# A change to a kernel

A Trainium2 kernel in raw Bass. Each change is traced through the code before it is run; then its result is given, and at the end why.

## The inputs

From the reference program:

~~~python
kernel_name = 'mk_metaformer_d1_conv_nchw128_r2_7d71d3'
_drawn_inputs = setup_inputs
def setup_inputs(seed: int=0):
    np.random.seed(seed)
    _w = jnp.asarray
    def _rec_inputs():
        import jax
        import jax.numpy as jnp
        _gk = jax.random.key(seed)
        x = 7.22e-05 + 1 * jax.random.normal(jax.random.fold_in(_gk, 1), (16, 64, 32, 32), jnp.float32)
        return x
    x = _rec_inputs()
    def _L0_conv_setup():
        import jax, jax.numpy as jnp
        import numpy as np
        from jax import lax
        def _conv2d_nchw(x, w, pad_h):
            return lax.conv_general_dilated(x, w, window_strides=(1, 1), padding=((pad_h, pad_h), (0, 0)), dimension_numbers=('NCHW', 'OIHW', 'NCHW'))
        key = jax.random.key(seed)
        ks = jax.random.split(key, 7)
        B, C, S, W = (16, 64, 32, 32)
        NH = 64
        return {'image': jax.random.normal(ks[0], (B, C, S, W), dtype=jnp.float32), 'w_itos': jax.random.normal(ks[1], (4 * NH, C, 3, 1), dtype=jnp.float32) * 0.05, 'b_itos': jax.random.normal(ks[2], (4 * NH,), dtype=jnp.float32) * 0.05, 'w_stos': jax.random.normal(ks[3], (4 * NH, NH, 3, 1), dtype=jnp.float32) * 0.05, 'b_stos': jax.random.normal(ks[4], (4 * NH,), dtype=jnp.float32) * 0.05, 'h0': jax.random.normal(ks[5], (NH, W, 1), dtype=jnp.float32), 'c0': jax.random.normal(ks[6], (NH, W, 1), dtype=jnp.float32)}
    _L0_conv_all = _L0_conv_setup()
    _L0_conv_in = {k: v for k, v in _L0_conv_all.items() if k in ('w_itos', 'b_itos', 'w_stos', 'b_stos', 'h0', 'c0')}
    del _L0_conv_all
    def _L0_ffn_setup():
        import jax, jax.numpy as jnp
        import numpy as np
        B, S, D, E, H, O, K = (256, 1024, 64, 32, 256, 64, 8)
        key = jax.random.key(seed)
        k0, k1, k2, k3 = jax.random.split(key, 4)
        x = jax.random.normal(k0, (B, S, D), dtype=jnp.float32)
        gate_w = jax.random.normal(k1, (E, D), dtype=jnp.float32) * (1.0 / np.sqrt(D))
        gate_b = jnp.zeros((E,), dtype=jnp.float32)
        weight1 = jax.random.uniform(k2, (E, D + 1, H), dtype=jnp.float32, minval=-1.0, maxval=1.0) * (1.0 / np.sqrt(D + 1))
        weight2 = jax.random.uniform(k3, (E, H + 1, O), dtype=jnp.float32, minval=-1.0, maxval=1.0) * (1.0 / np.sqrt(H + 1))
        return {'x': x, 'gate_w': gate_w, 'gate_b': gate_b, 'weight1': weight1, 'weight2': weight2}
    _L0_ffn_all = _L0_ffn_setup()
    _L0_ffn_in = {k: v for k, v in _L0_ffn_all.items() if k in ('gate_w', 'gate_b', 'weight1', 'weight2')}
    del _L0_ffn_all
    return {'x': x, 'L0_conv_w_itos': _L0_conv_in['w_itos'], 'L0_conv_b_itos': _L0_conv_in['b_itos'], 'L0_conv_w_stos': _L0_conv_in['w_stos'], 'L0_conv_b_stos': _L0_conv_in['b_stos'], 'L0_conv_h0': _L0_conv_in['h0'], 'L0_conv_c0': _L0_conv_in['c0'], 'L0_ffn_gate_w': _L0_ffn_in['gate_w'], 'L0_ffn_gate_b': _L0_ffn_in['gate_b'], 'L0_ffn_weight1': _L0_ffn_in['weight1'], 'L0_ffn_weight2': _L0_ffn_in['weight2']}
def setup_inputs(seed=0):
    import zlib
    import numpy as np
    out = dict(_drawn_inputs(seed))
    spreads = {'L0_ffn_gate_b': (0.0, 0.1)}
    factors = {'L0_conv_b_stos': 3.137,
     'L0_ffn_gate_w': 8.0,
     'L0_ffn_weight1': 8.0,
     'L0_ffn_weight2': 8.0}
    for name, (base, spread) in spreads.items():
        noise = np.random.default_rng([zlib.crc32(name.encode()), seed]).standard_normal(out[name].shape)
        drawn = base * np.exp(spread * noise) if base else spread * noise
        out[name] = jnp.asarray(drawn.astype(out[name].dtype))
    for name, factor in factors.items():
        out[name] = (out[name] * factor).astype(out[name].dtype)
    return out
~~~

## The kernel

This version passes the check below. Parts that the changes do not touch are left out, as marked.

~~~python
from contextlib import ExitStack
import concourse.bass as bass
from concourse import mybir
F32 = mybir.dt.float32
F16 = mybir.dt.float16
ACT = mybir.ActivationFunctionType
ALU = mybir.AluOpType
AX = mybir.AxisListType
B, C, S, W = 16, 64, 32, 32
E, K, H = 32, 8, 256
NB = B // 2
COLS = NB * W
RT = 4
TOK = RT * W
NT = S // RT
NG = NB // 2
QUAD = 4
GATES = 4 * C
GATE_ORDER = (3, 2, 0, 1)
PAD = W + 2
W_STACKS = ((1, 0, 0), (1, 1, 1), (1, 2, 2), (1, 0, 1), (0, 0, 0), (0, 1, 1), (0, 0, 1))
H_PARTS, H_PAIR, X_PARTS, X_PAIR = (0, 1, 2), 3, (4, 5), 6
H_STACKS, X_STACKS = range(4), range(4, 7)
EPS_CONV, EPS_FFN = 1e-6, 1e-5
YS = 4
DMA = 16
BN = 6
X_LOADS = ((0, 1), (1, 2), (2, 4), (4, 8))
AHEAD = 3
class Tile:
    def __init__(self, n, half, par):
        self.n, self.half, self.par = n, half, par
    def shift(self, d):
        p = self.par + d
        return Tile(self.n + d, self.half + p // 2, p % 2)
def known(v):
    return isinstance(v, int)
def wait(eng, sem, value):
    if not known(value) or value > 0:
        eng.wait_ge(sem, value)
def metaformer(nc, x, w_itos, b_itos, w_stos, b_stos, h0, c0, gate_w, gate_b, w1, w2, out, scratch0, scratch1):
    ctx = ExitStack()
    with ctx:
        def sb(name, shape, dt=F32):
            return ctx.enter_context(nc.sbuf_tensor(name, shape, dt))
        def sem(name):
            return ctx.enter_context(nc.semaphore(name))
# ... lines 48 to 87 left out
        xtok = sb("xtok", [128, NT, B, C])
        st1 = sb("st1", [128, B, BN])
        v1 = sb("v1", [128, 4, B])
        r1 = sb("r1", [128, B])
        r1t = sb("r1t", [B, TOK])
        rbf = sb("rbf", [128, NG, TOK])
        lgr = sb("lgr", [128, NG, TOK])
        lg = sb("lg", [128, NG, NT, TOK])
        top = sb("top", [128, NG, K])
        top_e = sb("top_e", [128, NG, K])
        gb_max = sb("gb_max", [128, NG])
        gb_sub = sb("gb_sub", [128, NG])
        esum = sb("esum", [128, NG])
        rsum = sb("rsum", [128, NG])
        pooled = sg_o[:, :].rearrange("p (g c) -> p g c", c=C)
# ... lines 103 to 106 left out
        unpicked = [tail_room[:, NT * TOK * g:NT * TOK * g + NT * TOK] for g in range(NG)]
# ... lines 108 to 116 left out
        psum = [ctx.enter_context(nc.psum_tensor(f"ps{i}", [128, 512], F32)) for i in range(8)]
        ps_of, ps_ig = psum[0:2], psum[2:4]
        ps_t = psum[4:6]
        ps_lg, ps_r = psum[6], psum[7]
        PICK_BANKS = psum[4:6] + psum[0:2]
        HID_BANKS = psum[0:2] + psum[4:6]
        HT_BANKS = psum[2:4] + psum[6:8]
        OT_BANKS = (psum[1], psum[4])
        OB_BANK = psum[5]
        Y_BANKS = psum[6:8] + psum[2:4] + psum[0:2] + psum[4:6]
# ... lines 127 to 180 left out
        s_ft = sem("s_ft")
        s_xtok = sem("s_xtok")
        s_bn1 = sem("s_bn1")
        s_fin1 = sem("s_fin1")
        s_r1 = sem("s_r1")
        s_xts = sem("s_xts")
        s_rb1 = sem("s_rb1")
        s_r1t = sem("s_r1t")
        s_r1c = sem("s_r1c")
        s_scr1 = sem("s_scr1")
        s_rbf = sem("s_rbf")
        s_lg = sem("s_lg")
        s_lgm = sem("s_lgm")
        s_lgm7 = sem("s_lgm7")
        s_top = sem("s_top")
        s_sub = sem("s_sub")
        s_exp = sem("s_exp")
        s_tope = sem("s_tope")
        s_unp = sem("s_unp")
        s_pick = [sem(f"s_pick{g}") for g in range(NG)]
        s_pt = sem("s_pt")
        s_ptm = sem("s_ptm")
        s_pool = sem("s_pool")
        s_pe = sem("s_pe")
# ... lines 205 to 221 left out
        NSTK = 4
        def half(h):
            return slice(C * h, C * h + C)
        def hi_rows(h):
            return slice(C * h, C * h + C)
        def lo_rows(h):
            return slice(C * (1 - h), C * (1 - h) + C)
        block = ctx.enter_context(nc.Block())
        @block.sync
        def _(q):
            def load_x_in(t):
                q.wait_ge(s_p0t, 2 * t.n)
                for h in range(2):
                    q.dma_start(x_in[half(h), :, :], x_cm[h, :, :, bass.ds(t.n * TOK, TOK)]).then_inc(s_xin, DMA)
            def store_r0(t):
                q.wait_ge(s_r0c, t.n)
                q.dma_start(scratch0[t.par], r0t[:, t.par, :]).then_inc(s_scr0, DMA)
            def spread_r0(t):
                q.wait_ge(s_scr0, DMA * t.n)
                for h in range(2):
                    q.dma_start(rb[half(h), :, :], scratch0[t.par].rearrange("(b h) t -> h b t", h=2)[h]
                                .partition_broadcast(C)).then_inc(s_rb, DMA)
            def stack_x(t):
                for h in (1, 0):
                    q.wait_ge(s_xhi[h], t.n + 1)
                    hi = x_parts[t.par][h][hi_rows(h), :, :]
                    pair = x_pair[t.par][h]
                    q.dma_start(pair[0:C, 1:RT, :], hi[:, 0:RT - 1, :]).then_inc(s_stk, DMA)
                    q.dma_start(pair[C:2 * C, :, :], hi).then_inc(s_stk, DMA)
                for h in range(2):
                    q.dma_start(x_pair[1 - t.par][h][0:C, 0:1, :], x_parts[t.par][h][hi_rows(h), RT - 1:RT, :]) \
                        .then_inc(s_below, DMA)
            def spread_r1(t):
                q.wait_ge(s_r1c, t.n + 1)
                q.dma_start(scratch1[:, :], r1t[:, :]).then_inc(s_scr1, DMA)
                q.wait_ge(s_scr1, DMA * (t.n + 1))
                r_g = scratch1.rearrange("(g q) t -> q g t", q=QUAD)
                for k in range(QUAD):
                    q.dma_start(rbf[E * k:E * k + E, :, :], r_g[k].partition_broadcast(E)).then_inc(s_rbf, DMA)
            def keep_x1(t):
                q.wait_ge(s_x1, RT * (t.n + 1))
                q.dma_start(xc[:, :, bass.ds(t.n, 1), :], x1t[:, t.par, :, :].unsqueeze(2)).then_inc(s_x1f, DMA)
            def phase(t, first=False, left=AHEAD):
                if not first and left >= AHEAD:
                    load_x_in(t.shift(AHEAD))
                if not first:
                    keep_x1(t.shift(-1))
                if left > 0:
                    stack_x(t.shift(1))
                if left > 1:
                    store_r0(t.shift(2))
                    spread_r0(t.shift(2))
                if not first:
                    spread_r1(t.shift(-1))
            t0, t7 = Tile(0, 0, 0), Tile(NT - 1, (NT - 1) // 2, 1)
            def load_x(k):
                a, b = X_LOADS[k]
                for h in range(2):
                    q.dma_start(xc[half(h), :, a:b, :], x_cm[h, :, :, a * TOK:b * TOK]
                                .rearrange("c b (n t) -> c b n t", t=TOK)).then_inc(s_x[k], DMA)
# ... lines 282 to 325 left out
        def _(p):
# ... lines 327 to 340 left out
            def rsqrt0(t):
                p.wait_ge(s_fin0, 5 * (t.n + 1))
                if known(t.n) and t.n == 2:
                    p.wait_ge(s_xs, 2)
                elif not known(t.n) or t.n > 2:
                    p.wait_ge(s_r0t, t.n - 2)
                p.tensor_tensor(r0[:, t.par, :], v0[:, t.par, 1, :], pow_exp[:, :], ALU.pow).then_inc(s_r0, 1)
            def rsqrt1(t):
                p.wait_ge(s_fin1, 5 * (t.n + 1))
                p.tensor_tensor(r1[:, :], v1[:, 1, :], pow_exp[:, :], ALU.pow).then_inc(s_r1, 1)
            def scale_tokens(t):
                p.wait_ge(s_r1, t.n + 1)
                here = xtok[:, bass.ds(t.n, 1), :, :].rearrange("p t b c -> p (t b) c")
                p.tensor_tensor(here, here, r1[:, :].unsqueeze(2).to_broadcast([128, B, C]), ALU.mult) \
                    .then_inc(s_xts, 1)
            def residual(t, i):
                n = RT * t.n + i
                p.wait_ge(s_h32, n + 1)
                rows = slice(W * i, W * i + W)
                p.tensor_tensor(x1t[:, t.par, :, rows].unsqueeze(2), xc[:, :, bass.ds(t.n, 1), rows],
                                h32[:, i % 2, :].rearrange("p (b w) -> p b w", w=W).unsqueeze(2), ALU.add) \
                    .then_inc(s_x1, 1)
            def scale_logits(t):
                p.wait_ge(s_lgr, t.n + 1)
                p.wait_ge(s_rbf, QUAD * DMA * (t.n + 1))
                p.tensor_tensor(lg[:, :, bass.ds(t.n, 1), :], lgr[:, :, :].unsqueeze(2), rbf[:, :, :].unsqueeze(2),
                                ALU.mult).then_inc(s_lgm, 1)
            def scale_rows(t, before):
                p.wait_ge(s_rb, 2 * DMA * t.n)
                for h in range(2):
                    p.wait_ge(s_xlo[h], t.n)
                p.tensor_tensor(xr[:, :, :, :],
                                xc[:, :, 1:, :][:, :, bass.ds(before, 1), :]
                                .rearrange("p b n (s w) -> p (n s) b w", w=W),
                                rb[:, :, :].rearrange("p b (s w) -> p s b w", w=W), ALU.mult).then_inc(s_xr, 1)
            def lo_of_x(t):
                p.wait_ge(s_xhi[0], t.n + 1)
                p.tensor_tensor(x_parts[t.par][0][lo_rows(0), :, :],
                                xr[half(0), :, :, :].rearrange("p s b w -> p s (b w)"),
                                x_parts[t.par][0][hi_rows(0), :, :], ALU.subtract).then_inc(s_xlo[0], 1)
            def phase(t, first=False, left=AHEAD):
                if not first:
                    residual(t, 0)
                if left > 0:
                    scale_rows(t.shift(1), t.n)
                if left > 1:
                    rsqrt0(t.shift(2))
                if first:
                    residual(t, 0)
                residual(t, 1)
                if not first:
                    rsqrt1(t.shift(-1))
                if left > 0:
                    if first:
                        p.wait_ge(s_x1, 2)
                    else:
                        p.wait_ge(s_r1, t.n)
                    lo_of_x(t.shift(1))
                    p.wait_ge(s_xlo[0], t.n + 2)
                residual(t, 2)
                if not first:
                    scale_tokens(t.shift(-1))
                residual(t, 3)
                if not first:
                    p.wait_ge(s_x1f, DMA * t.n)
                    scale_logits(t.shift(-1))
# ... lines 407 to 420 left out
                t = Tile(2 * k + 1, k, 1)
                phase(t)
                phase(t.shift(1))
            for left in (2, 1, 0):
                phase(t7.shift(-left), left=left)
            rsqrt1(t7)
            scale_tokens(t7)
            for g in range(NG - 1):
                p.wait_ge(s_unp, g + 1)
                tokens = lg[:, g, :, :].rearrange("p t k -> p (t k)")
                p.tensor_tensor(tokens, tokens, unpicked[g], ALU.subtract).then_inc(s_pick[g], 1)
        @block.scalar
        def _(a):
            def hi_of_x0():
                for h in (1, 0):
                    for k in range(2):
                        a.wait_ge(s_xst, k + 1)
                        ins = a.activation(x_parts[0][h][hi_rows(h), :, 4 * W * k:4 * W * k + 4 * W]
                                           .rearrange("p s (b w) -> p s b w", w=W),
                                           ps_t[k][half(h), :].rearrange("p (b s w) -> p s b w", s=RT, w=W), ACT.Copy)
                    ins.then_inc(s_xhi[h], 1)
            def hi_of_x(t):
                a.wait_ge(s_conv, RT * t.n - 3)
                for h in (1, 0):
                    a.wait_ge(s_xr, t.n)
                    a.activation(x_parts[t.par][h][hi_rows(h), :, :],
                                 xr[half(h), :, :, :].rearrange("p s b w -> p s (b w)"), ACT.Copy).then_inc(s_xhi[h], 1)
            def hi_part(n, slot, par):
                for h in range(2):
                    a.activation(h_stk[par][h][hi_rows(h), :, 1:W + 1],
                                 h32[half(h), slot, :].rearrange("p (b w) -> p b w", w=W), ACT.Copy) \
                        .then_inc(s_hhi, 1)
            def step(t, i, between=None):
                n, par = RT * t.n + i, i % 2
                a.wait_ge(s_gof, n + 1)
                wait(a, s_h32, n)
                a.activation(sg_o[:, :], ps_of[par][:, 0:COLS], ACT.Sigmoid, bias=bias[:, 3:4]).then_inc(s_so, 1)
                wait(a, s_cell, n)
                a.activation(sg_f[:, :], ps_of[par][:, COLS:2 * COLS], ACT.Sigmoid, bias=bias[:, 2:3]) \
                    .then_inc(s_sf, 1)
                a.wait_ge(s_h32, n + 1)
                hi_part(n, par, 1 - par)
                if between:
                    keep_tokens(between)
                a.wait_ge(s_gig, n + 1)
                a.activation(sg_i[:, :], ps_ig[par][:, 0:COLS], ACT.Sigmoid, bias=bias[:, 0:1]).then_inc(s_ig, 1)
                a.activation(th_g[:, :], ps_ig[par][:, COLS:2 * COLS], ACT.Tanh, bias=bias[:, 1:2]) \
                    .then_inc(s_ig, 1)
            def keep_tokens(t):
                for k in range(2):
                    a.wait_ge(s_ft, 2 * t.n + k + 1)
                    a.activation(xtok[:, bass.ds(t.n, 1), 8 * k:8 * k + 8, :].rearrange("p t b c -> p t (b c)"),
                                 ps_t[k][:, :].unsqueeze(1), ACT.Copy).then_inc(s_xtok, 1)
            def keep_r0t(t):
                a.wait_ge(s_r0t, t.n)
                if not known(t.n) or t.n > 2:
                    a.wait_ge(s_scr0, DMA * (t.n - 2))
                a.activation(r0t[:, t.par, :], ps_r[0:B, 0:TOK], ACT.Copy).then_inc(s_r0c, 1)
            def keep_r1t(t):
                a.wait_ge(s_r1t, t.n + 1)
                a.activation(r1t[:, :], ps_r[0:B, 0:TOK], ACT.Copy).then_inc(s_r1c, 1)
            def keep_logits(t):
                a.wait_ge(s_lg, t.n + 1)
                a.activation(lgr[:, :, :].rearrange("p g t -> p (g t)"), ps_lg[:, :], ACT.Copy).then_inc(s_lgr, 1)
            def phase(t, first=False, left=AHEAD):
                step(t, 0, between=None if first else t.shift(-1))
                if left > 0:
                    hi_of_x(t.shift(1))
                step(t, 1)
                if left > 1:
                    keep_r0t(t.shift(2))
                step(t, 2)
                if not first:
                    keep_r1t(t.shift(-1))
                    keep_logits(t.shift(-1))
                step(t, 3)
            t0, t7 = Tile(0, 0, 0), Tile(NT - 1, (NT - 1) // 2, 1)
            a.wait_ge(s_mask, QUAD * QUAD)
            a.activation(pmean[:, :], mask[:, :], ACT.Sigmoid).then_inc(s_warm, 1)
            a.wait_ge(s_wld, 4 * DMA)
            for n in H_STACKS:
                for d, tap in enumerate(W_STACKS[n][1:]):
                    a.activation(w_stack[:, :, n, C * d:C * d + C], w_rows[:, :, 1, tap:3 * C:3], ACT.Copy) \
                        .then_inc(s_whs, 1)
            def hi_of_weights(n):
                a.wait_ge(s_wt, min(n // 2 * 2 + 2, len(W_STACKS)))
                a.activation(w_hi[:, n, :], psum[n // 2][:, GATES * (n % 2):GATES * (n % 2) + GATES], ACT.Copy) \
                    .then_inc(s_whi, 1)
# ... lines 509 to 521 left out
            with a.Fori(0, (NT - 4) // 2) as k:
                t = Tile(2 * k + 1, k, 1)
                phase(t)
                phase(t.shift(1))
            for left in (2, 1, 0):
                phase(t7.shift(-left), left=left)
            keep_tokens(t7)
            a.wait_ge(s_lgm, NT - 1)
            keep_logits(t7)
            def exponentials(g):
                a.wait_ge(s_sub, 2 * g + 2)
                tokens = lg[:, g, :, :].rearrange("p t k -> p (t k)")
                a.activation(tokens, tokens, ACT.Exp, bias=gb_sub[:, g:g + 1], accum_out=esum[:, g:g + 1]) \
                    .then_inc(s_exp, 1)
                a.activation(top_e[:, g, :], top[:, g, :], ACT.Exp, bias=gb_sub[:, g:g + 1]).then_inc(s_exp, 1)
            def keep_picks(g):
                if g == 0:
                    a.wait_ge(s_x1f, DMA * NT)
                if g > 1:
                    a.wait_ge(s_pool, g - 1)
                for k in range(2):
                    a.wait_ge(s_pt, 2 * g + k + 1)
                    a.activation(pick_t[:, g % 2, 4 * k:4 * k + 4, :].rearrange("p t e -> p (t e)"),
                                 PICK_BANKS[2 * (g % 2) + k][:, :], ACT.Copy).then_inc(s_ptm, 1)
# ... lines 546 to 560 left out
            a.wait_ge(s_oi, 1)
            a.activation(o_img[:, :], psum[0][:, :], ACT.Copy).then_inc(s_oie, 1)
        @block.vector
        def _(v):
            def variances(t, st, var, s_bn, count, s_fin, eps):
                v.wait_ge(s_bn, count)
                v.tensor_tensor(var[:, 0, :], st[:, :, 1], st[:, :, 4], ALU.subtract).then_inc(s_fin, 1)
                v.tensor_scalar(var[:, 1, :], st[:, :, 2], 1.0 / C, eps, ALU.mult, ALU.add).then_inc(s_fin, 1)
                v.wait_ge(s_fin, 5 * t.n + 2)
                v.scalar_tensor_tensor(var[:, 2, :], var[:, 0, :], 0.25, var[:, 0, :], ALU.mult, ALU.mult) \
                    .then_inc(s_fin, 1)
                v.scalar_tensor_tensor(var[:, 3, :], st[:, :, 5], 1.0 / C, var[:, 1, :], ALU.mult, ALU.add) \
                    .then_inc(s_fin, 1)
                v.wait_ge(s_fin, 5 * t.n + 4)
                v.tensor_tensor(var[:, 1, :], var[:, 2, :], var[:, 3, :], ALU.add).then_inc(s_fin, 1)
            def stats0(t, banks, k):
                if k == 0 and (not known(t.n) or t.n > 1):
                    v.wait_ge(s_r0, t.n - 1)
                v.wait_ge(s_p0t, 2 * t.n + k + 1)
                for b in range(8):
                    ins = v.bn_stats(st0[:, t.par, 8 * k + b, :], banks[k][:, C * b:C * b + C])
                ins.then_inc(s_bn0, 1)
            def variances0(t):
                variances(t, st0[:, t.par, :, :], v0[:, t.par, :, :], s_bn0, 2 * t.n + 2, s_fin0, EPS_CONV)
            def scale_tokens0():
                v.wait_ge(s_r0, 1)
                for k in range(2):
                    v.tensor_tensor(xtok[:, 0, 8 * k:8 * k + 8, :], ps_t[k][:, :].rearrange("p (b c) -> p b c", c=C),
                                    r0[:, 0, 8 * k:8 * k + 8].unsqueeze(2).to_broadcast([128, 8, C]), ALU.mult) \
                        .then_inc(s_xs, 1)
            def lo_of_x0():
                for h in (1, 0):
                    v.wait_ge(s_xhi[h], 1)
                    for k in range(2):
                        cols = slice(4 * W * k, 4 * W * k + 4 * W)
                        ins = v.tensor_tensor(x_parts[0][h][lo_rows(h), :, cols].rearrange("p s (b w) -> p s b w", w=W),
                                              ps_t[k][half(h), :].rearrange("p (b s w) -> p s b w", s=RT, w=W),
                                              x_parts[0][h][hi_rows(h), :, cols]
                                              .rearrange("p s (b w) -> p s b w", w=W), ALU.subtract)
                    ins.then_inc(s_xlo[h], 1)
            def lo_of_x(t):
                v.wait_ge(s_xhi[1], t.n + 1)
                v.tensor_tensor(x_parts[t.par][1][lo_rows(1), :, :],
                                xr[half(1), :, :, :].rearrange("p s b w -> p s (b w)"),
                                x_parts[t.par][1][hi_rows(1), :, :], ALU.subtract).then_inc(s_xlo[1], 1)
            def lo_part(n, slot, par):
                for h in range(2):
                    v.wait_ge(s_hhi, 2 * (n + 1) + h + 1)
                    v.tensor_tensor(h_stk[par][h][lo_rows(h), :, 1:W + 1],
                                    h32[half(h), slot, :].rearrange("p (b w) -> p b w", w=W),
                                    h_stk[par][h][hi_rows(h), :, 1:W + 1], ALU.subtract).then_inc(s_hlo, 1)
                for h in range(2):
                    hi = h_stk[par][h][hi_rows(h), :, 1:W + 1]
                    v.tensor_copy(h_pair[par][h][0:C, :, 1:W + 1], hi).then_inc(s_hpair, 1)
                    v.tensor_copy(h_pair[par][h][C:2 * C, :, 0:W], hi).then_inc(s_hpair, 1)
            def step(t, i):
                n, par = RT * t.n + i, i % 2
                v.wait_ge(s_so, n + 1)
                wait(v, s_cell, n)
                if not (known(t.n) and n < 2):
                    v.wait_ge(s_x1, n - 1)
                v.tensor_tensor(h32[:, par, :], cell[:, par, :], sg_o[:, :], ALU.mult).then_inc(s_h32, 1)
                lo_part(n, par, 1 - par)
                v.wait_ge(s_sf, n + 1)
                v.tensor_tensor(fc[:, :], sg_f[:, :], cell[:, par, :], ALU.mult).then_inc(s_prod, 1)
                v.wait_ge(s_ig, 2 * n + 2)
                v.tensor_tensor(ig[:, :], sg_i[:, :], th_g[:, :], ALU.mult).then_inc(s_prod, 1)
                v.wait_ge(s_prod, 2 * n + 2)
                v.tensor_tensor(cell[:, 1 - par, :], fc[:, :], ig[:, :], ALU.add).then_inc(s_cell, 1)
            def stats1(t):
                v.wait_ge(s_xtok, 2 * t.n + 2)
                for b in range(B):
                    ins = v.bn_stats(st1[:, b, :], xtok[:, bass.ds(t.n, 1), b, :].rearrange("p t c -> p (t c)"))
                ins.then_inc(s_bn1, 1)
            def variances1(t):
                variances(t, st1, v1, s_bn1, t.n + 1, s_fin1, EPS_FFN)
            def phase(t, first=False, left=AHEAD):
                ahead = t.shift(AHEAD)
                for i in range(RT):
                    step(t, i)
                    if i == 0 and first:
                        center_gate()
                    if i == 2 and first:
                        keep_gate()
                    if i == 0 and not first:
                        stats1(t.shift(-1))
                    if i == 1 and not first:
                        variances1(t.shift(-1))
                    if i == 1 and left > 0:
                        lo_of_x(t.shift(1))
                    if i == 2 and left >= AHEAD:
                        stats0(ahead, ps_t, 0)
                    if i == 3 and left >= AHEAD:
                        stats0(ahead, ps_t, 1)
                        variances0(ahead)
# ... lines 656 to 668 left out
            v.wait_ge(s_wstep, 2)
            v.tensor_scalar(w_mean[:, :, :], w_mean[:, :, :], 1.0 / C, None, ALU.mult).then_inc(s_wstep, 1)
            v.wait_ge(s_wstep, 3)
            for n in X_STACKS:
# ... lines 673 to 676 left out
            def lo_of_weights(n):
                v.wait_ge(s_whi, min(n // 2 * 2 + 2, len(W_STACKS)))
                v.tensor_tensor(w_lo[:, n, :], psum[n // 2][:, GATES * (n % 2):GATES * (n % 2) + GATES],
                                w_hi[:, n, :], ALU.subtract).then_inc(s_wlo, 1)
            v.wait_ge(s_init, 4 * DMA)
            lo_part(-1, 1, 0)
# ... lines 683 to 690 left out
            def center_gate():
                v.wait_ge(s_wld2, (2 + QUAD + 1) * DMA)
                v.tensor_reduce(gw_mean[:, :], gw_rows[:, :], AX.X, ALU.add).then_inc(s_gws, 1)
                v.wait_ge(s_gws, 1)
                v.tensor_scalar(gw_mean[:, :], gw_mean[:, :], 1.0 / C, None, ALU.mult).then_inc(s_gws, 1)
                v.wait_ge(s_gws, 2)
                for h in range(2):
                    blk = gw_rows[E * h:E * h + E, C * h:C * h + C]
                    v.tensor_scalar(blk, blk, gw_mean[E * h:E * h + E, :], None, ALU.subtract).then_inc(s_gws, 1)
            def keep_gate():
                v.wait_ge(s_gwt, 1)
                v.tensor_copy(gw[:, :], ps_lg[:, 256:256 + 2 * E]).then_inc(s_gwc, 1)
                v.tensor_copy(b2[:, :], ps_lg[0:C, 384:384 + E]).then_inc(s_gwc, 1)
            phase(t0, first=True)
            with v.Fori(0, (NT - 4) // 2) as k:
                t = Tile(2 * k + 1, k, 1)
                phase(t)
                phase(t.shift(1))
            for left in (2, 1, 0):
                phase(t7.shift(-left), left=left)
            stats1(t7)
            variances1(t7)
            def tokens(g):
                return lg[:, g, :, :].rearrange("p t k -> p (t k)")
            def best(g):
                v.max(top[:, g, :], tokens(g)).then_inc(s_top, 1)
                v.wait_ge(s_top, g + 1)
                v.tensor_tensor(gb_max[:, g:g + 1], top[:, g, 0:1], gbias[:, :], ALU.add).then_inc(s_sub, 1)
                v.wait_ge(s_sub, 2 * g + 1)
                v.tensor_tensor(gb_sub[:, g:g + 1], gbias[:, :], gb_max[:, g:g + 1], ALU.subtract).then_inc(s_sub, 1)
            def pick(g):
                v.wait_ge(s_exp, 2 * g + 2)
                v.match_replace(unpicked[g], top_e[:, g, :], tokens(g), 0.0).then_inc(s_unp, 1)
                v.reciprocal(rsum[:, g:g + 1], esum[:, g:g + 1]).then_inc(s_rsum, 1)
            v.wait_ge(s_lgr, NT)
            v.wait_ge(s_rb1, 1)
            v.tensor_tensor(lg[:, :, NT - 1, :], lgr[:, :, :], psum[0][:, :].rearrange("p (g t) -> p g t", t=TOK),
                            ALU.mult).then_inc(s_lgm7, 1)
            v.wait_ge(s_lgm7, 1)
            v.wait_ge(s_lgm, NT - 1)
            best(0)
            best(1)
            pick(0)
            best(2)
            pick(1)
            best(3)
            pick(2)
            pick(3)
            v.wait_ge(s_unp, NG)
            v.tensor_tensor(tokens(NG - 1), tokens(NG - 1), unpicked[NG - 1], ALU.subtract).then_inc(s_pick[NG - 1], 1)
            v.wait_ge(s_pool, NG)
            v.wait_ge(s_rsum, NG)
            v.tensor_tensor(pooled[:, :, :], psum[2][:, 0:NG * C].rearrange("p (g c) -> p g c", c=C),
                            rsum[:, :].unsqueeze(2).to_broadcast([128, NG, C]), ALU.mult).then_inc(s_pe, 1)
            v.wait_ge(s_mask, QUAD * QUAD)
            v.tensor_tensor(rmask[:, :, :], rsum[:, :].unsqueeze(2).to_broadcast([128, NG, QUAD]),
                            mask[:, :].unsqueeze(1).to_broadcast([128, NG, QUAD]), ALU.mult).then_inc(s_rsum, 1)
            v.wait_ge(s_pe, 1)
            v.tensor_reduce(pmean[:, :], pooled[:, :, :], AX.X, ALU.add).then_inc(s_pe, 1)
            v.wait_ge(s_pe, 2)
            v.scalar_tensor_tensor(pooled[:, :, :], pmean[:, :].unsqueeze(2).to_broadcast([128, NG, C]), -1.0 / C,
                                   pooled[:, :, :], ALU.mult, ALU.add).then_inc(s_pe, 1)
            for k in range(4):
                v.wait_ge(s_ht, k + 1)
                v.tensor_copy(hid_t[:, 2 * k:2 * k + 2, :, :].rearrange("p q k j -> p (q k j)"), HT_BANKS[k][:, :]) \
                    .then_inc(s_hte, 1)
            for m in range(2):
                v.wait_ge(s_o, m + 1)
                v.tensor_tensor(o_t[:, :, B * m:B * m + B].rearrange("p i (q j) -> p i q j", j=QUAD),
                                OT_BANKS[m][0:C, :].rearrange("p (q j i) -> p i q j", q=4, j=QUAD)[:, 0:B, :, :],
                                b2[:, B * m:B * m + B].rearrange("p (q j) -> p q j", j=QUAD).unsqueeze(1)
                                .to_broadcast([C, B, 4, QUAD]), ALU.add).then_inc(s_oe, 1)
            v.wait_ge(s_ot, 1)
            v.wait_ge(s_rsum, NG + 1)
            for g in range(NG):
                v.tensor_tensor(o_blk[:, g, :, :], OB_BANK[:, C * g:C * g + C].unsqueeze(1).to_broadcast([128, QUAD, C]),
                                rmask[:, g, :].unsqueeze(2).to_broadcast([128, QUAD, C]), ALU.mult).then_inc(s_ob, 1)
            for n in range(2 * NB):
                b, k = n // 2, n % 2
# ... lines 770 to 772 left out
                v.tensor_tensor(y[:, b % YS, 512 * k:512 * k + 512], Y_BANKS[n % 8][:, :],
                                xc[:, b, 4 * k:4 * k + 4, :].rearrange("p t k -> p (t k)"), ALU.add).then_inc(s_ye, 1)
        @block.tensor
        def _(pe):
            def turn(out_, in_, rows):
                return pe.transpose(out_, in_, ident[0:rows, 0:rows])
            def conv_rows(t, i):
                n, par = RT * t.n + i, i % 2
                if i == 0:
                    pe.wait_ge(s_stk, DMA * NSTK * (t.n + 1))
                    if not known(t.n) or t.n > 0:
                        pe.wait_ge(s_below, 2 * DMA * t.n)
                    for h in range(2):
                        pe.wait_ge(s_xlo[h], t.n + 1)
                if not (known(t.n) and n < 2):
                    pe.wait_ge(s_ig, 2 * (n - 1))
                for gate in range(4):
                    bank = (ps_of, ps_ig)[gate // 2][par]
                    cols = slice(COLS * (gate % 2), COLS * (gate % 2) + COLS)
                    gate_w = slice(C * GATE_ORDER[gate], C * GATE_ORDER[gate] + C)
                    above = x_parts[1 - t.par if i == 0 else t.par]
                    for m, (w, stack, row) in enumerate(((w_hi[:, X_PARTS[0], gate_w], above, (i - 1) % RT),
                                                         (w_hi[:, X_PARTS[1], gate_w], x_parts[t.par], i),
                                                         (w_lo[:, X_PAIR, gate_w], x_pair[t.par], i))):
                        for h in range(2):
                            ins = pe.matmul(bank[half(h), cols], w, stack[h][:, row, :],
                                            start=gate % 2 == 0 and m == 0, stop=False)
                ins.then_inc(s_conv, 1)
            def conv_state(t, i, between=None):
                n, par = RT * t.n + i, i % 2
                pe.wait_ge(s_hlo, 2 * n + 2)
                for pair in range(2):
                    bank = (ps_of, ps_ig)[pair][par]
                    for m, (w, stack, tap) in enumerate([(w_hi, h_stk, 0), (w_hi, h_stk, 1), (w_hi, h_stk, 2),
                                                         (w_lo, h_stk, 2), (w_lo, h_pair, 0)]):
                        n_stack = H_PAIR if m == 4 else H_PARTS[tap]
                        if m == 4 and pair == 0:
                            pe.wait_ge(s_hpair, 4 * n + 4)
                        for gate in (2 * pair, 2 * pair + 1):
                            cols = slice(COLS * (gate % 2), COLS * (gate % 2) + COLS)
                            for h in range(2):
                                ins = pe.matmul(bank[half(h), cols], w[:, n_stack, C * GATE_ORDER[gate]:][:, 0:C],
                                                stack[par][h][:, :, tap:tap + W], start=False,
                                                stop=m == 4 and gate % 2 == 1)
                    ins.then_inc((s_gof, s_gig)[pair], 1)
                    if pair == 0 and between:
                        turn_x1(*between)
            def turn_in(banks, image):
                for k in range(2):
                    for b in range(4):
                        ins = turn(banks[k][:, 128 * b:128 * b + 128], image(4 * k + b), 128)
                    ins.then_inc(s_p0t, 1)
            def turn_r0(t):
                pe.wait_ge(s_r0, t.n + 1)
                turn(ps_r[0:B, 0:TOK], r0[:, t.par, :], 128).then_inc(s_r0t, 1)
            def turn_x1(t, stats):
                pe.wait_ge(s_x1, RT * (t.n + 1))
                for k in range(2):
                    if k == 1:
                        pe.wait_ge(s_bn0, stats)
                    for b in range(4):
                        ins = turn(ps_t[k][:, 128 * b:128 * b + 128], x1t[:, t.par, 4 * k + b, :], 128)
                    ins.then_inc(s_ft, 1)
            def logits(t):
                for g in range(NG):
                    for j in range(2):
                        ins = pe.matmul(ps_lg[C * j:C * j + C, TOK * g:TOK * g + TOK], gw[:, :],
                                        x1t[:, t.par, 2 * g + j, :], start=g == 0, stop=g == NG - 1)
                ins.then_inc(s_lg, 1)
            def turn_r1(t):
                pe.wait_ge(s_r1, t.n + 1)
                turn(ps_r[0:B, 0:TOK], r1[:, :], 128).then_inc(s_r1t, 1)
            def phase(t, first=False, left=AHEAD):
                for i in range(RT):
                    conv_state(t, i, between=None if first or i else (t.shift(-1), 2 * NT if left < 2 else 2 * t.n + 6))
                    if i == 2 and left >= AHEAD:
                        if first:
                            pe.wait_ge(s_bn0, 2 * AHEAD)
                            turn_in(ps_t, lambda b: xc[:, b, AHEAD, :])
                        else:
                            pe.wait_ge(s_xtok, 2 * t.n)
                            pe.wait_ge(s_xin, 2 * DMA * t.n)
                            turn_in(ps_t, lambda b: x_in[:, b, :])
                    if i == 1 and not first:
                        logits(t.shift(-1))
                    if i < RT - 1:
                        conv_rows(t, i + 1)
                    elif left > 0:
                        conv_rows(t.shift(1), 0)
                    if i == 1 and left > 1:
                        turn_r0(t.shift(2))
                    if i == 1 and first:
                        pe.wait_ge(s_gws, 4)
                        turn(ps_lg[:, 256:256 + 2 * E], gw_rows[:, :], 2 * E)
                        turn(ps_lg[0:C, 384:384 + E], b2_rows[:, :], E).then_inc(s_gwt, 1)
                    if i == 3 and first:
                        pe.wait_ge(s_gwc, 2)
                    if i == 2 and not first:
                        if left > 1:
                            pe.wait_ge(s_r0c, t.n + 2)
                        turn_r1(t.shift(-1))
# ... lines 874 to 879 left out
            def turn_weights(n):
                for m in range(2):
                    ins = turn(psum[n // 2][:, GATES * (n % 2) + 128 * m:][:, 0:128], w_stack[:, m, n, :], 128)
                ins.then_inc(s_wt, 1)
# ... lines 884 to 920 left out
            def turn_picks(g):
                pe.wait_ge(s_pick[g], 1)
                wait(pe, s_ptm, 2 * (g - 1))
                for k in range(2):
                    for m in range(4):
                        ins = turn(PICK_BANKS[2 * (g % 2) + k][:, 128 * m:128 * m + 128], lg[:, g, 4 * k + m, :], 128)
                    ins.then_inc(s_pt, 1)
            def pool(g):
                pe.wait_ge(s_ptm, 2 * g + 2)
                pe.wait_ge(s_xts, NT)
                for m in range(NT):
                    for k in range(QUAD):
                        ins = pe.matmul(psum[2][E * k:E * k + E, C * g:C * g + C], pick_t[:, g % 2, m, E * k:E * k + E],
                                        xtok[:, m, QUAD * g + k, :], start=g + m == 0,
                                        stop=g == NG - 1 and m == NT - 1)
                ins.then_inc(s_pool, 1)
# ... lines 937 to 989 left out
_INS = ["x", "L0_conv_w_itos", "L0_conv_b_itos", "L0_conv_w_stos", "L0_conv_b_stos", "L0_conv_h0", "L0_conv_c0",
        "L0_ffn_gate_w", "L0_ffn_gate_b", "L0_ffn_weight1", "L0_ffn_weight2"]
def kernel(**inputs):
# ... lines 993 to 997 left out
    for name in _INS:
        a = np.ascontiguousarray(inputs[name])
        arrays[f"in_{name}"] = a
        args.append(nc.dram_tensor(f"in_{name}", a.shape, F32, kind="ExternalInput").ap())
    args.append(nc.dram_tensor("out", (B, C, S, W), F32, kind="ExternalOutput").ap())
    args.append(nc.dram_tensor("scratch0", (2, B, TOK), F32, kind="Internal").ap())
    args.append(nc.dram_tensor("scratch1", (B, TOK), F32, kind="Internal").ap())
# ... lines 1005 to 1008 left out
~~~

## The check

Each version is built for the chip and then run in the instruction-level simulator with its race detector on. The run must end, and the outputs must be finite and agree with the reference within bounds. A version can fail by a data race, a semaphore race, a deadlock, NaN or inf, wrong values, a read of memory that it has not written, or a refusal by the build. The simulator fills memory that was never written with NaN and refuses most reads of bytes that still belong to an earlier tile.

## Change 1, to the kernel above

~~~diff
--- before.py
+++ after.py
@@ -22,6 +22,7 @@
 H_PARTS, H_PAIR, X_PARTS, X_PAIR = (0, 1, 2), 3, (4, 5), 6
 H_STACKS, X_STACKS = range(4), range(4, 7)
 EPS_CONV, EPS_FFN = 1e-6, 1e-5
+EARLY = 6
 YS = 4
 DMA = 16
 BN = 6
@@ -93,6 +94,7 @@
         rbf = sb("rbf", [128, NG, TOK])
         lgr = sb("lgr", [128, NG, TOK])
         lg = sb("lg", [128, NG, NT, TOK])
+        cands = sb("cands", [128, NG, 2 * K])
         top = sb("top", [128, NG, K])
         top_e = sb("top_e", [128, NG, K])
         gb_max = sb("gb_max", [128, NG])
@@ -192,6 +194,7 @@
         s_lg = sem("s_lg")
         s_lgm = sem("s_lgm")
         s_lgm7 = sem("s_lgm7")
+        s_early = sem("s_early")
         s_top = sem("s_top")
         s_sub = sem("s_sub")
         s_exp = sem("s_exp")
@@ -424,8 +427,9 @@
             for left in (2, 1, 0):
                 phase(t7.shift(-left), left=left)
             rsqrt1(t7)
+            p.wait_ge(s_xtok, 2 * NT)
             scale_tokens(t7)
-            for g in range(NG - 1):
+            for g in range(1, NG):
                 p.wait_ge(s_unp, g + 1)
                 tokens = lg[:, g, :, :].rearrange("p t k -> p (t k)")
                 p.tensor_tensor(tokens, tokens, unpicked[g], ALU.subtract).then_inc(s_pick[g], 1)
@@ -450,11 +454,13 @@
                     a.activation(h_stk[par][h][hi_rows(h), :, 1:W + 1],
                                  h32[half(h), slot, :].rearrange("p (b w) -> p b w", w=W), ACT.Copy) \
                         .then_inc(s_hhi, 1)
-            def step(t, i, between=None):
+            def step(t, i, between=None, final=False):
                 n, par = RT * t.n + i, i % 2
                 a.wait_ge(s_gof, n + 1)
                 wait(a, s_h32, n)
                 a.activation(sg_o[:, :], ps_of[par][:, 0:COLS], ACT.Sigmoid, bias=bias[:, 3:4]).then_inc(s_so, 1)
+                if final:
+                    return
                 wait(a, s_cell, n)
                 a.activation(sg_f[:, :], ps_of[par][:, COLS:2 * COLS], ACT.Sigmoid, bias=bias[:, 2:3]) \
                     .then_inc(s_sf, 1)
@@ -493,7 +499,7 @@
                 if not first:
                     keep_r1t(t.shift(-1))
                     keep_logits(t.shift(-1))
-                step(t, 3)
+                step(t, 3, final=left == 0)
             t0, t7 = Tile(0, 0, 0), Tile(NT - 1, (NT - 1) // 2, 1)
             a.wait_ge(s_mask, QUAD * QUAD)
             a.activation(pmean[:, :], mask[:, :], ACT.Sigmoid).then_inc(s_warm, 1)
@@ -525,6 +531,7 @@
                 phase(t.shift(1))
             for left in (2, 1, 0):
                 phase(t7.shift(-left), left=left)
+            a.wait_ge(s_bn1, NT + 1)
             keep_tokens(t7)
             a.wait_ge(s_lgm, NT - 1)
             keep_logits(t7)
@@ -613,13 +620,15 @@
                     hi = h_stk[par][h][hi_rows(h), :, 1:W + 1]
                     v.tensor_copy(h_pair[par][h][0:C, :, 1:W + 1], hi).then_inc(s_hpair, 1)
                     v.tensor_copy(h_pair[par][h][C:2 * C, :, 0:W], hi).then_inc(s_hpair, 1)
-            def step(t, i):
+            def step(t, i, final=False):
                 n, par = RT * t.n + i, i % 2
                 v.wait_ge(s_so, n + 1)
                 wait(v, s_cell, n)
                 if not (known(t.n) and n < 2):
                     v.wait_ge(s_x1, n - 1)
                 v.tensor_tensor(h32[:, par, :], cell[:, par, :], sg_o[:, :], ALU.mult).then_inc(s_h32, 1)
+                if final:
+                    return
                 lo_part(n, par, 1 - par)
                 v.wait_ge(s_sf, n + 1)
                 v.tensor_tensor(fc[:, :], sg_f[:, :], cell[:, par, :], ALU.mult).then_inc(s_prod, 1)
@@ -627,6 +636,9 @@
                 v.tensor_tensor(ig[:, :], sg_i[:, :], th_g[:, :], ALU.mult).then_inc(s_prod, 1)
                 v.wait_ge(s_prod, 2 * n + 2)
                 v.tensor_tensor(cell[:, 1 - par, :], fc[:, :], ig[:, :], ALU.add).then_inc(s_cell, 1)
+            def best_early(g):
+                v.wait_ge(s_lgm, EARLY)
+                v.max(cands[:, g, 0:K], lg[:, g, 0:EARLY, :].rearrange("p t k -> p (t k)")).then_inc(s_early, 1)
             def stats1(t):
                 v.wait_ge(s_xtok, 2 * t.n + 2)
                 for b in range(B):
@@ -637,7 +649,10 @@
             def phase(t, first=False, left=AHEAD):
                 ahead = t.shift(AHEAD)
                 for i in range(RT):
-                    step(t, i)
+                    step(t, i, final=left == 0 and i == RT - 1)
+                    if left == 0 and i > 0:
+                        for g in ((0,), (1,), (2, 3))[i - 1]:
+                            best_early(g)
                     if i == 0 and first:
                         center_gate()
                     if i == 2 and first:
@@ -708,13 +723,19 @@
                 phase(t.shift(1))
             for left in (2, 1, 0):
                 phase(t7.shift(-left), left=left)
-            stats1(t7)
-            variances1(t7)
+            for k in range(2):
+                v.wait_ge(s_ft, 2 * NT - 1 + k)
+                for b in range(8):
+                    ins = v.bn_stats(st1[:, 8 * k + b, :], ps_t[k][:, C * b:C * b + C])
+                ins.then_inc(s_bn1, 1)
+            variances(t7, st1, v1, s_bn1, NT + 1, s_fin1, EPS_FFN)
             def tokens(g):
                 return lg[:, g, :, :].rearrange("p t k -> p (t k)")
             def best(g):
-                v.max(top[:, g, :], tokens(g)).then_inc(s_top, 1)
-                v.wait_ge(s_top, g + 1)
+                v.max(cands[:, g, K:2 * K], lg[:, g, EARLY:NT, :].rearrange("p t k -> p (t k)")).then_inc(s_top, 1)
+                v.wait_ge(s_top, 2 * g + 1)
+                v.max(top[:, g, :], cands[:, g, :]).then_inc(s_top, 1)
+                v.wait_ge(s_top, 2 * g + 2)
                 v.tensor_tensor(gb_max[:, g:g + 1], top[:, g, 0:1], gbias[:, :], ALU.add).then_inc(s_sub, 1)
                 v.wait_ge(s_sub, 2 * g + 1)
                 v.tensor_tensor(gb_sub[:, g:g + 1], gbias[:, :], gb_max[:, g:g + 1], ALU.subtract).then_inc(s_sub, 1)
@@ -728,23 +749,24 @@
                             ALU.mult).then_inc(s_lgm7, 1)
             v.wait_ge(s_lgm7, 1)
             v.wait_ge(s_lgm, NT - 1)
+            v.wait_ge(s_early, NG)
             best(0)
             best(1)
             pick(0)
+            v.wait_ge(s_unp, 1)
+            v.tensor_tensor(tokens(0), tokens(0), unpicked[0], ALU.subtract).then_inc(s_pick[0], 1)
             best(2)
             pick(1)
             best(3)
             pick(2)
             pick(3)
-            v.wait_ge(s_unp, NG)
-            v.tensor_tensor(tokens(NG - 1), tokens(NG - 1), unpicked[NG - 1], ALU.subtract).then_inc(s_pick[NG - 1], 1)
-            v.wait_ge(s_pool, NG)
             v.wait_ge(s_rsum, NG)
-            v.tensor_tensor(pooled[:, :, :], psum[2][:, 0:NG * C].rearrange("p (g c) -> p g c", c=C),
-                            rsum[:, :].unsqueeze(2).to_broadcast([128, NG, C]), ALU.mult).then_inc(s_pe, 1)
             v.wait_ge(s_mask, QUAD * QUAD)
             v.tensor_tensor(rmask[:, :, :], rsum[:, :].unsqueeze(2).to_broadcast([128, NG, QUAD]),
                             mask[:, :].unsqueeze(1).to_broadcast([128, NG, QUAD]), ALU.mult).then_inc(s_rsum, 1)
+            v.wait_ge(s_pool, NG)
+            v.tensor_tensor(pooled[:, :, :], psum[2][:, 0:NG * C].rearrange("p (g c) -> p g c", c=C),
+                            rsum[:, :].unsqueeze(2).to_broadcast([128, NG, C]), ALU.mult).then_inc(s_pe, 1)
             v.wait_ge(s_pe, 1)
             v.tensor_reduce(pmean[:, :], pooled[:, :, :], AX.X, ALU.add).then_inc(s_pe, 1)
             v.wait_ge(s_pe, 2)
@@ -776,7 +798,7 @@
         def _(pe):
             def turn(out_, in_, rows):
                 return pe.transpose(out_, in_, ident[0:rows, 0:rows])
-            def conv_rows(t, i):
+            def conv_rows(t, i, gates=4):
                 n, par = RT * t.n + i, i % 2
                 if i == 0:
                     pe.wait_ge(s_stk, DMA * NSTK * (t.n + 1))
@@ -786,7 +808,7 @@
                         pe.wait_ge(s_xlo[h], t.n + 1)
                 if not (known(t.n) and n < 2):
                     pe.wait_ge(s_ig, 2 * (n - 1))
-                for gate in range(4):
+                for gate in range(gates):
                     bank = (ps_of, ps_ig)[gate // 2][par]
                     cols = slice(COLS * (gate % 2), COLS * (gate % 2) + COLS)
                     gate_w = slice(C * GATE_ORDER[gate], C * GATE_ORDER[gate] + C)
@@ -798,22 +820,23 @@
                             ins = pe.matmul(bank[half(h), cols], w, stack[h][:, row, :],
                                             start=gate % 2 == 0 and m == 0, stop=False)
                 ins.then_inc(s_conv, 1)
-            def conv_state(t, i, between=None):
+            def conv_state(t, i, between=None, gates=4):
                 n, par = RT * t.n + i, i % 2
                 pe.wait_ge(s_hlo, 2 * n + 2)
-                for pair in range(2):
+                for pair in range((gates + 1) // 2):
                     bank = (ps_of, ps_ig)[pair][par]
                     for m, (w, stack, tap) in enumerate([(w_hi, h_stk, 0), (w_hi, h_stk, 1), (w_hi, h_stk, 2),
                                                          (w_lo, h_stk, 2), (w_lo, h_pair, 0)]):
                         n_stack = H_PAIR if m == 4 else H_PARTS[tap]
                         if m == 4 and pair == 0:
                             pe.wait_ge(s_hpair, 4 * n + 4)
-                        for gate in (2 * pair, 2 * pair + 1):
+                        last_gate = min(2 * pair + 1, gates - 1)
+                        for gate in range(2 * pair, last_gate + 1):
                             cols = slice(COLS * (gate % 2), COLS * (gate % 2) + COLS)
                             for h in range(2):
                                 ins = pe.matmul(bank[half(h), cols], w[:, n_stack, C * GATE_ORDER[gate]:][:, 0:C],
                                                 stack[par][h][:, :, tap:tap + W], start=False,
-                                                stop=m == 4 and gate % 2 == 1)
+                                                stop=m == 4 and gate == last_gate)
                     ins.then_inc((s_gof, s_gig)[pair], 1)
                     if pair == 0 and between:
                         turn_x1(*between)
@@ -844,7 +867,8 @@
                 turn(ps_r[0:B, 0:TOK], r1[:, :], 128).then_inc(s_r1t, 1)
             def phase(t, first=False, left=AHEAD):
                 for i in range(RT):
-                    conv_state(t, i, between=None if first or i else (t.shift(-1), 2 * NT if left < 2 else 2 * t.n + 6))
+                    conv_state(t, i, between=None if first or i else (t.shift(-1), 2 * NT if left < 2 else 2 * t.n + 6),
+                               gates=1 if left == 0 and i == RT - 1 else 4)
                     if i == 2 and left >= AHEAD:
                         if first:
                             pe.wait_ge(s_bn0, 2 * AHEAD)
@@ -856,7 +880,7 @@
                     if i == 1 and not first:
                         logits(t.shift(-1))
                     if i < RT - 1:
-                        conv_rows(t, i + 1)
+                        conv_rows(t, i + 1, gates=1 if left == 0 and i == RT - 2 else 4)
                     elif left > 0:
                         conv_rows(t.shift(1), 0)
                     if i == 1 and left > 1:
~~~

### Trace

1. The diff, in order.
 - `EARLY = 6`, the SBUF tile `cands` [128, 4, 16] and the semaphore `s_early`.
 - Pool tail: a wait `s_xtok` 16 before `scale_tokens(t7)`; the subtract loop now covers g = 1..3.
 - Scalar: `step(..., final)` returns after `sg_o` at n = 31; wait `s_bn1` 9 before `keep_tokens(t7)`.
 - Vector: `final` returns after `h32`; `best_early`; tile 7's statistics read `ps_t` directly; `best` uses two maxima and `s_top` counts 2g+1 and 2g+2; the g = 0 subtract moves here, the g = 3 subtract leaves; `rmask` moves ahead of the `s_pool` wait.
 - Tensor: `gates=1` for `conv_rows` and `conv_state` of n = 31, touching only `ps_of[1]`, columns 0:256.

2. Truncated last step, tensor side. `conv_rows(t7, 3, gates=1)` is issued after `conv_state(t7, 2)`. It waits `s_ig` 2*(31-1) = 60. Scalar adds 2 per step for n = 0..30, 62 in all, so 60 arrives with n = 29. `ins.then_inc(s_conv, 1)` still fires. `start` is true for gate 0, m = 0 for both halves, which sit in different quadrants.
 `conv_state` has `range((1 + 1) // 2)`, one pair, and `last_gate = min(1, 0)` = 0. Stop falls on m = 4, gate 0. For a full step `last_gate` is 1 and then 3, so `gate == last_gate` equals the old `gate % 2 == 1`. Its wait `s_hlo` is 64: `lo_part(-1)` gives 2 and n = 0..30 give 62. `s_hpair` is 128: 4 + 124. Both are reachable although n = 31 no longer adds.

3. Does anybody printed need what n = 31 stopped giving? Gate 0 is `GATE_ORDER` 3, read as `bias[:, 3:4]` into `sg_o` from columns 0:COLS; that is the only product needed for `h32`. Scalar waits `s_gof` 32, incremented for pair 0, and `s_h32` 31. Vector waits `s_so` 32, `s_cell` 31 (n = 30's increment) and `s_x1` 30. Pool's `residual(t7, 3)` waits `s_h32` 32, which is incremented before the return. `s_gig`, `s_sf`, `s_ig`, `s_prod`, `s_cell` and `s_hhi` stop short, but the waits for their n = 31 increments are all behind the two returns. The tensor tail and other waits among the omitted lines are partly left out: kernel.

4. Statistics from PSUM. Vector waits `s_ft` 2*8-1+k, so 15 then 16. `turn_x1` adds two per tile; tiles 0..6 add 14, so 15 is tile 7's first bank and 16 its second. While vector reads `ps_t[0]`, the tensor engine writes `ps_t[1]`, another bank.
 Column layout: transpose b of bank k writes 128*b + (h c), which is slot 8k+2b+h of `xtok` at 64 columns each; `C * b` with `st1[:, 8 * k + b, :]` matches what `keep_tokens` would copy.
 Could scalar's copy collide with these reads? The PSUM page of the Trainium skill says reads by two engines in one bank and quadrant collide too. `a.wait_ge(s_bn1, NT + 1)` is 9: `stats1` for tiles 0..6 gives 7 and the loop gives 2. Scalar therefore starts after the second bank's last `bn_stats`.

5. Does that ordering form a cycle? Vector's wait `s_ft` 15 needs `s_x1` 32, then `s_h32` 32, then `s_so` 32. Scalar issued that activation before waiting on `s_bn1`. Pool's items before residual 31 need `s_r1` 7 and `s_xlo`, none from scalar's tail. No cycle appears.

6. Reuse of `v1`, `r1` and `st1`. Old tile 7 statistics waited on `s_xtok`; the new ones do not. `variances` overwrites `v1` that `rsqrt1(t6)` reads. `s_ft` 15 follows `s_x1` 32, and residual 31 follows `rsqrt1(t6)` on pool; the same partitions stay on the same Q7 core, and the GPSIMD queue is strict FIFO per the Trainium skill. The old `st1` reads were completed by `s_fin` 34 in `variances1(t6)`.
 `rsqrt1(t7)` overwrites `r1`, which `turn_r1(t6)` reads. Its wait `s_fin1` 40 follows `s_ft` 15, following `s_so` 32, which scalar issues after `keep_r1t(t6)`; that one waited `s_r1t` 7. Ordered.
 The count in `variances`: `s_fin` 37, 39 and finally 40, as before.

7. Is `xtok` tile 7 still written before `scale_tokens(t7)`? The chain through statistics is gone, yet `p.wait_ge(s_xtok, 2 * NT)` is 16, exactly tile 7's second copy. The removed dependency is replaced.

8. `best_early`. In phase t7: i = 1 does g 0, i = 2 does g 1, i = 3 does g 2 and 3; `s_early` ends at 4. It waits `s_lgm` 6, which is tile 5's `scale_logits`, issued in pool phase t6. Reads cover tiles 0:6; pool's concurrent tile 6 write is disjoint. Pool's phase t7 needs no result of these maxima, so no deadlock.
 Input is 768 elements per partition, output 8 values in `cands[:, g, 0:8]`.

9. `best(g)`. The second max reads tiles 6:8 (256 elements) after `s_lgm7` 1 and `s_lgm` 7, and writes `cands[:, g, 8:16]`. Counts for g = 0: 1, 2; g = 1: 3, 4; g = 3: 7, 8. All increments of `s_top` printed are vector's. Both halves of `cands` are written and waited for (`s_early` 4, `s_top` 2g+1) before the third max. The top 8 of two top-8 lists, duplicates kept, equals the top 8 of the whole; values pass unchanged, so `match_replace` still matches. `cands` grows the partition by 256 bytes; the total is left out.
 Does scalar's in-place exponential overwrite `lg` too early? It waits `s_sub` 2g+2, behind `s_top` 2g+2 and `s_early` 4.

10. Subtractions. After `pick(0)`, `s_unp` 1 guards vector's in-place subtract, then `s_pick[0]` goes to 1. Pool g = 1, 2, 3 waits `s_unp` 2, 3, 4, reached by `pick(1)`, `pick(2)`, `pick(3)`. Each `s_pick[g]` has exactly one incrementer. `pick(g)` waited `s_exp` 2g+2, so scalar's write of `tokens(g)` is behind it.
 `turn_picks(0)` writes banks 4 and 5, last read by `keep_tokens(t7)`; `s_pick[0]` follows `s_exp` 2, issued on scalar after those copies. Bank 0 for g = 1 was read for `s_lgm7`, earlier on vector than `s_unp` 2. Bank 1 was last read by scalar at n = 31. Bank 2, written by `pool`, was last read at n = 30, before `s_so` 32 in scalar order.

11. `rmask` earlier. Its inputs are `rsum` (`s_rsum` 4) and `mask` (`s_mask` 16); it raises `s_rsum` to 5 as before, and the `o_blk` loop waits NG + 1 = 5. `pooled` sits on `sg_o`, last read by vector for `h32` at n = 31. Whether `rmask` or `unpicked` overlays a live buffer is partly left out: kernel; nothing printed shows a conflict.

12. Weighing. Shortened counts meet every printed wait, moved reads have replacement waits, and the max split is exact. The riskiest new access is vector's direct read of `ps_t` beside scalar's copy, closed by `a.wait_ge(s_bn1, NT + 1)`. The residual risk is an omitted tail wait on a full n = 31 count, or an overlay under `rmask`. The expectation is that the version passes.

Verdict before the run: it passes the check (chance of passing: 85 in 100).

### Result

The version passed the check.

## Why change 1 passed

A near version failed with a data race:

~~~text
RaceCondition: Single-core race (core 0)
READ(xtok) without proper synchronization with prior op WRITE(xtok) which is Activation instruction #260, but this READ is only synchronized with Activation instructions through #259.
Prior Instruction I-1083 : ACT Activation wait:S[s_ft]>=15 out=[dt.float32@xtok_set+7168:[[8192, 128], [1, 512]]] in=[dt.float32@ps4_set:[[512, 128], [1, 512]], 0, 1, 0] func=ActivationFunctionType.Copy  update:S[s_xtok]++1
[cut]
~~~

From that version to this one:

~~~diff
--- before.py
+++ after.py
@@ -428,4 +428,5 @@
                 phase(t7.shift(-left), left=left)
             rsqrt1(t7)
+            p.wait_ge(s_xtok, 2 * NT)
             scale_tokens(t7)
             for g in range(1, NG):
~~~

The riskiest spot is Pool's `scale_tokens(t7)`, which rescales `xtok` in place. In the kernel above, `stats1(t7)` waited on `s_xtok` 16 before raising `s_bn1`. `variances1(t7)`, `rsqrt1(t7)` and `s_r1` 8 followed, so waiting on `s_r1` implied that both scalar copies had landed.

The change feeds tile 7's `bn_stats` from `ps_t` behind `s_ft` 15 and 16, so `s_r1` 8 no longer says anything about tile 7 of `xtok`. The scalar copy now even waits for `s_bn1` 9. `p.wait_ge(s_xtok, 2 * NT)` restores the edge: 16 is reached only with tile 7's second copy.

The near version lacks exactly that line. Its message names the scalar write at `xtok_set+7168`, released by `S[s_ft]>=15`. 7168 is 7 x 16 x 64, the start of tile 7, and 512 elements are the first half. The message as printed here is cut before the reading instruction; it is likely `scale_tokens(t7)`.

The deciding rule comes from the message: a read needs synchronization with the prior write. The architecture page of the Trainium skill agrees that engines synchronize only through semaphores. A chip run of the near version: not run.

The two engines' reads of `ps_t` are kept apart by `a.wait_ge(s_bn1, NT + 1)`, that is 7 + 2 = 9.

The trace in hindsight. The forecast was right. Step 7 decided it: it saw that the chain through the statistics was gone and that the wait at 16 replaces it, which the near version's race confirms. Steps 3, 9 and 11 left the omitted tail waits, the SBUF total and possible overlays under `rmask` or `unpicked` open. The pass settles these for the build and the simulator's check, not for a chip. Step 6 rested `v1`'s reuse on the per-core order of the Pool queue; the pass shows no complaint from the checker there and nothing more.

When a consumer is moved to read PSUM directly instead of the SBUF copy, list every later reader or writer of that copy that was ordered only through the old consumer's wait, and check that each still has a wait that implies the last copy: its own at that copy's count, or one on something that follows it.
